# A change to a kernel

A Trainium2 kernel in Tile for eight cores. Each change is traced through the code before it is run; then its result is given, and at the end why.

## The inputs

From the reference program:

~~~python
kernel_name = 'mk_hybrid_d1_jaxref_r8_09c3fc'
~~~

The reference program's inputs, by name, type and shape, before any split over the cores:

~~~text
L0_attn_a_x: bfloat16 [8, 1024, 128]
L0_attn_a_ln_g: bfloat16 [128]
L0_attn_a_ln_b: bfloat16 [128]
L0_attn_a_in_w: bfloat16 [512, 128]
L0_attn_a_conv_w: bfloat16 [256, 1, 4]
L0_attn_a_conv_b: bfloat16 [256]
L0_attn_a_xproj_w: bfloat16 [33, 256]
L0_attn_a_dt_w: bfloat16 [256, 1]
L0_attn_a_dt_b: bfloat16 [256]
L0_attn_a_A_log: bfloat16 [16]
L0_attn_a_D: bfloat16 [256]
L0_attn_a_out_w: bfloat16 [128, 256]
L0_attn_b_Wqkv: bfloat16 [128, 128]
L0_attn_b_temp: bfloat16 [16, 1]
L0_attn_b_Wout: bfloat16 [128, 128]
L0_attn_b_bout: bfloat16 [128]
L0_ffn_router_w: bfloat16 [8, 128]
L0_ffn_w1: bfloat16 [8, 128, 256]
L0_ffn_w2: bfloat16 [8, 256, 128]
~~~

## The kernel

This version passes the check below. Parts that the changes do not touch are left out, as marked.

~~~python
import math
from contextlib import ExitStack
from concourse import mybir
from concourse.masks import make_identity
from concourse.kernels.custom_comms.mesh import tile_mesh_allgather_device
BF = mybir.dt.bfloat16
F32 = mybir.dt.float32
ALU = mybir.AluOpType
ACT = mybir.ActivationFunctionType
AX = mybir.AxisListType
ET = mybir.EngineType
P = 128
S = 1024
NB = 8
DI = 256
NS = 16
NE = 8
NH = 16
CH = 512
CB = 4
# ... lines 21 to 33 stand in the diff
    V, A, G, T = nc.vector, nc.scalar, nc.gpsimd, nc.tensor
    out = outs[0]
    I = {k.replace("L0_", ""): v[tuple(slice(None) for _ in v.shape)] for k, v in ins.items()}
    with ExitStack() as es:
        cst = es.enter_context(tc.sbuf_pool(name="cst", bufs=1))
        wk = es.enter_context(tc.sbuf_pool(name="wk", bufs=2))
        sm = es.enter_context(tc.sbuf_pool(name="sm", bufs=3))
        ps_es = ExitStack()
        pb = ps_es.enter_context(tc.psum_pool(name="pb", bufs=2))
        pm = ps_es.enter_context(tc.psum_pool(name="pm", bufs=3))
        py = ps_es.enter_context(tc.psum_pool(name="py", bufs=2))
        po = ps_es.enter_context(tc.psum_pool(name="po", bufs=1))
        ss = ps_es.enter_context(tc.sbuf_pool(name="ss", bufs=1))
        mmpool = [pm]
        def ct(shape, dt, name):
            return cst.tile(shape, dt, name=name)
        def st(shape, dt, name):
            return ss.tile(shape, dt, name=name)
# ... lines 52 to 58 stand in the diff
        xpw = ct([33, DI], BF, "xpw")
        dtw = ct([1, DI], BF, "dtw")
        alog = ct([P, NS], BF, "alog")
        outw = ct([P, DI], BF, "outw")
        rw = ct([NE, P], BF, "rw")
        w1 = ct([P, NE, DI], BF, "w1")
        w2 = ct([P, NE, 2, P], BF, "w2")
        wqkv = ct([P, P], BF, "wqkv")
        wout = ct([P, P], BF, "wout")
        bout = ct([P, P], BF, "bout")
        tempb = ct([P, NH], BF, "tempb")
        prm = ct([P, 8], BF, "prm")
# ... lines 71 to 84 stand in the diff
        ldp(nc.sync, "attn_a_D", 6, 2)
        nc.sync.dma_start(out=inw[:, 2:4, :], in_=iv[:, 2:4, :])
        nc.sync.dma_start(out=outw[:], in_=I["attn_a_out_w"])
        def late_loads():
            nc.sync.dma_start(out=rw[:], in_=I["ffn_router_w"])
            nc.sync.dma_start(out=w1[:], in_=I["ffn_w1"].rearrange("e c f -> c e f"))
            nc.sync.dma_start(out=w2[:], in_=I["ffn_w2"].rearrange("e (h f) d -> f e h d", f=P))
            nc.sync.dma_start(out=wqkv[:], in_=I["attn_b_Wqkv"])
            nc.sync.dma_start(out=wout[:], in_=I["attn_b_Wout"])
            nc.sync.dma_start(out=bout[:], in_=I["attn_b_bout"].rearrange("(o n) -> o n", o=1).to_broadcast([P, P]))
            nc.sync.dma_start(out=tempb[:], in_=I["attn_b_temp"].rearrange("h o -> o h").to_broadcast([P, NH]), allow_slow_non_contiguous=True)
        A.preload_act_table_set("silu_and_others")
        ident = ct([P, P], BF, "ident")
# ... lines 98 to 100 left out
        mhalf = ct([P, 8], F32, "mhalf")
        G.memset(mhalf[:], -0.5)
        G.tensor_copy(prmf[:, 0:2], prm[:, 0:2])
        lng, lnb = prmf[:, 0:1], prmf[:, 1:2]
        convb, dtb, dsk = prmf[:, 2:4], prmf[:, 4:6], prmf[:, 6:8]
        xnT = st([P, 4 + S], BF, "xnT")
        V.memset(xnT[:, 0:4], 0.0)
        zero = ct([P, CH], BF, "zero")
        V.memset(zero[:], 0.0)
        def warm(n):
            for _ in range(n):
                ps = py.tile([P, CH], F32, name="acc", tag="acc")
                T.matmul(ps[:], zero[:, 0:P], zero[:], start=True, stop=True)
        warm(9)
        def ln_stats(src, nb, tag):
            st_ = sm.tile([P, nb, 6], F32, name="st" + tag, tag="st" + tag)
            for b in range(nb):
                V.bn_stats(st_[:, b, :], src(b))
            mean = sm.tile([P, nb], F32, name="mean" + tag, tag="mean" + tag)
            var = sm.tile([P, nb], F32, name="var" + tag, tag="var" + tag)
            d = sm.tile([P, nb], F32, name="d" + tag, tag="d" + tag)
            V.tensor_tensor(d[:], st_[:, :, 1], st_[:, :, 4], ALU.subtract)
            V.tensor_tensor(var[:], st_[:, :, 2], st_[:, :, 5], ALU.add)
            V.tensor_tensor(mean[:], st_[:, :, 1], st_[:, :, 4], ALU.add)
            V.scalar_tensor_tensor(d[:], d[:], 0.25, d[:], ALU.mult, ALU.mult)
            V.tensor_scalar(mean[:], mean[:], 0.5, None, ALU.mult)
            V.scalar_tensor_tensor(var[:], var[:], 1.0 / P, d[:], ALU.mult, ALU.add)
            return mean, var
# ... lines 129 to 132 left out
        res = ct([P, NB, P], F32, "res")
        xn = st([P, NB, P], BF, "xn")
        lnst = {}
        def ln_a(c):
            mean, var = ln_stats(lambda b: x_sb[:, c, b, :], CB, f"a{c}")
            vv = ct([P, 2, CB], F32, f"vv{c}")
            V.tensor_scalar(vv[:, 1, :], var[:], 1.0 + EPS, EPS * EPS, ALU.mult, ALU.add)
            V.tensor_scalar(vv[:, 0, :], var[:], EPS, None, ALU.add)
            G.tensor_tensor(vv[:, 1, :], vv[:, 1, :], mhalf[:, 0:CB], ALU.pow)
            lnst[c] = (mean, vv)
        def ln_r1(c):
            mean, vv = lnst[c]
            G.tensor_tensor(vv[:, 0, :], vv[:, 0, :], mhalf[:, 0:CB], ALU.pow)
        def ln_apply(c):
            mean, vv = lnst[c]
# ... lines 148 to 162 stand in the diff
            G.tensor_tensor(mr1[c][:], mean[:], vv[:, 0, :], ALU.mult)
        def res_part(c):
            for b in range(CB):
                V.tensor_scalar(res[:, c * CB + b, :], x_sb[:, c, b, :], r1p[c][:, b : b + 1], mr1[c][:, b : b + 1], ALU.mult, ALU.subtract)
        ln_a(0)
        wsc = st([P, 2, 4, P], BF, "wsc")
        wt = st([P, 2, 4, P], BF, "wt")
        for h in range(2):
            for k in range(4):
                V.tensor_scalar(wsc[:, h, k, :], inw[:, h, :], convw[:, h, k : k + 1], None, ALU.mult)
        wps = []
        for h in range(2):
            ps = mm([P, 4, P], BF)
# ... lines 176 to 185 left out
        psx = po.tile([P, 4, P], BF, name="macc", tag="macc")
        for h in range(2):
            T.transpose(psx[:, h, 0:33], xpw[:, h * P : (h + 1) * P], ident[0:33, 0:33])
        psw = py.tile([P, 2, DI], F32, name="acc", tag="acc")
# ... lines 190 to 207 left out
        xs = st([P, 2, S], BF, "xs")
        sz = st([P, 2, S], BF, "sz")
        delta = st([P, 2, S], F32, "delta")
        cdram = nc.dram_tensor("c_scratch", [2, NS, CH], BF)
        BC = ct([P, NB, 32], F32, "BC")
# ... lines 213 to 215 left out
        owT = ct([P, 2, P], BF, "owT")
        wqT = ct([P, P], BF, "wqT")
        woT = ct([P, P], BF, "woT")
        rwT = ct([P, NE], BF, "rwT")
        diagD = ct([P, 2, P], BF, "diagD")
        hmask = ct([P, NH], BF, "hmask")
        us = {}
        def conv_mm(c, h):
            psf = mm([P, CH])
            for k in range(4):
# ... lines 226 to 233 stand in the diff
            A.activation(sz[:, h, c * CH : (c + 1) * CH], psf[:], ACT.Silu)
        def dt_part(c, h):
            cs = slice(c * CH, (c + 1) * CH)
            psf = mm([P, CH])
            for hh in range(2):
                T.matmul(psf[:], wdt[:, hh, h * P : (h + 1) * P], xs[:, hh, cs], start=(hh == 0), stop=(hh == 1))
            A.activation(delta[:, h, cs], psf[:], ACT.Softplus, bias=dtb[:, h : h + 1])
        def u_part(c, h, E):
            cs = slice(c * CH, (c + 1) * CH)
            if h == 0:
                us[c] = ss.tile([P, 2, CH], BF, name="u", tag="u", bufs=1)
            E.tensor_tensor(us[c][:, h, :], delta[:, h, cs], xs[:, h, cs], ALU.mult)
        def bc_part(c):
            cs = slice(c * CH, (c + 1) * CH)
            psf = mm([P, CB, 32])
            for j in range(CB):
# ... lines 250 to 256 stand in the diff
            for hh in range(2):
                T.matmul(psf[0:NS, :], xpT[:, hh, 17:33], xs[:, hh, cs], start=(hh == 0), stop=(hh == 1))
            copy(csb[:, c, :], psf[0:NS, :])
            nc.sync.dma_start(out=cdram[c], in_=csb[:, c, :])
        Cbs = {}
        def c_bcast(c, g):
            t = ss.tile([P, 4, CH], BF, name="Cb", tag="Cb", bufs=6)
            nc.sync.dma_start(out=t[:], in_=cdram[c : c + 1, g * 4 : (g + 1) * 4, :].to_broadcast([P, 4, CH]))
            Cbs[(c, g)] = t
        def ut_part(c, copy):
            ps = [mm([P, 2, DI], BF) for _ in range(2)]
# ... lines 268 to 273 left out
        def build_D(c, n):
            d = ss.tile([P, 2, CB, P], BF, name="Dt", tag="Dt", bufs=4)
            G.affine_select(
                out=d[:],
                in_=BC[:, c * CB : (c + 1) * CB, n : n + 2].rearrange("p b n -> p n b").unsqueeze(3).to_broadcast([P, 2, CB, P]),
                pattern=[[0, 2], [0, CB], [1, P]], compare_op=ALU.is_equal, fill=0.0, base=0, channel_multiplier=-1,
            )
            Dts[(c, n)] = d[:, 0]
            Dts[(c, n + 1)] = d[:, 1]
        for h in range(2):
            silu_xs(0, h)
        ln_apply(1)
        A.preload_act_table_set("softplus")
        bc_part(0)
# ... lines 288 to 293 stand in the diff
            c_bcast(0, g)
        late_loads()
        u_part(0, 0, V)
        u_part(0, 1, V)
        A.preload_act_table_set(SETE)
        ut_part(0, V.tensor_copy)
        G.tensor_copy(prmf[:, 6:8], prm[:, 6:8])
        def prep_a():
            ps = mm([P, 4, P], BF)
# ... lines 303 to 305 left out
        def prep_d():
            for h in range(2):
                G.affine_select(
                    out=diagD[:, h, :], in_=dsk[:, h : h + 1].to_broadcast([P, P]), pattern=[[1, P]],
                    compare_op=ALU.is_equal, fill=0.0, base=0, channel_multiplier=-1,
                )
        def prep_b():
            ps = mm([P, 4, P], BF)
            for h in range(2):
                T.transpose(ps[:, h, :], outw[:, h * P : (h + 1) * P], ident[:])
            T.transpose(ps[:, 2, :], wqkv[:], ident[:])
            T.transpose(ps[:, 3, :], wout[:], ident[:])
            ps2 = mm([P, NE], BF)
            T.transpose(ps2[:], rw[:], ident[0:NE, 0:NE])
            A.copy(owT[:], ps[:, 0:2])
            A.copy(wqT[:], ps[:, 2])
            A.copy(woT[:], ps[:, 3])
            A.copy(rwT[:], ps2[:])
        x1 = ct([P, NB, P], F32, "x1")
        x2 = ct([P, NB, P], F32, "x2")
# ... lines 326 to 333 stand in the diff
            A.activation(t[:], delta[:, :, c * CH : (c + 1) * CH], ACT.Exp, scale=negA[:, n : n + 1])
            dAs[(c, n)] = t
        def e_b(c, n):
            for h in range(2):
                bp = pb.tile([P, CH], F32, name="bp", tag="bp")
                for j in range(CB):
                    T.matmul(bp[:, j * P : (j + 1) * P], uT[:, c * CB + j, h * P : (h + 1) * P], Dts[(c, n)][:, j, :], start=True, stop=True)
                bps[(c, n, h)] = bp
        def e_scan(c, n):
            hs = ss.tile([P, 2, CH], BF, name="hs", tag="hs", bufs=6)
            hss[(c, n)] = hs
            for h in range(2):
                init = 0.0 if c == 0 else hlast[:, n, h : h + 1]
                V.tensor_tensor_scan(hs[:, h, :], dAs[(c, n)][:, h, :], bps[(c, n, h)][:], init, ALU.mult, ALU.add)
        def e_last(n):
            A.copy(hlast[:, n, :], hss[(0, n)][:, :, CH - 1])
        def e_cmul(c, n, E):
# ... lines 351 to 366 stand in the diff
            tps[(c, n)] = tp
        def e_tc(c, n):
            sc = ss.tile([P, CB, DI], BF, name="sc", tag="sc", bufs=2)
            for j in range(CB):
                A.activation(sc[:, j, :], tps[(c, n)][:, j, :], ACT.Copy, scale=BC[:, c * CB + j, 16 + n : 17 + n])
            scs[(c, n)] = sc
        def e_ta(c, n):
            for j in range(CB):
                for h in range(2):
                    T.matmul(ysd[(c, h)][:, j * P : (j + 1) * P], scs[(c, n)][:, j, h * P : (h + 1) * P], ident[:], start=False, stop=False, skip_group_check=True)
        for c in range(2):
            for n in range(NS):
# ... lines 379 to 387 left out
                at(g, lambda c=c, n=n: e_scan(c, n))
                if c == 0:
                    at(g + 1.1, lambda n=n: e_last(n))
                if n in (T0, T1)[c]:
                    at(g + 1.2, lambda c=c, n=n: e_tt(c, n))
# ... lines 393 to 408 stand in the diff
        at(5.35, lambda: dt_part(1, 0))
# ... lines 410 to 418 stand in the diff
        at(0.7, lambda: ln_r1(1))
# ... lines 420 to 513 stand in the diff
            for f in range(2):
                hp = mm([P, CH])
                T.matmul(hp[:], w1[:, e, f * P : (f + 1) * P], mo["xT"][:], start=True, stop=True)
# ... lines 517 to 525 stand in the diff
            oe = mm([P, CB, P])
            for j in range(CB):
                for f in range(2):
                    T.matmul(oe[:, j, :], gst[e][:, f, j * P : (j + 1) * P], w2[:, e, f, :], start=(f == 0), stop=(f == 1))
# ... lines 530 to 536 stand in the diff
                    A.activation(pe[:, j, :], mo[("oe", e)][:, j, :], ACT.Copy, scale=mo["wr"][:, j, e : e + 1])
            mo[("pe", e)] = pe
        def q_acc(e):
            T.matmul(mo["acc"][:].rearrange("p a b -> p (a b)"), ident[:], mo[("pe", e)][:].rearrange("p a b -> p (a b)"), start=(e == 0), stop=(e == NE - 1))
        def q_x2():
# ... lines 542 to 548 stand in the diff
        at(22.6, q_tp)
        at(23.0, q_xT)
        at(23.4, q_lg)
        at(24.05, q_top)
# ... lines 553 to 708 stand in the diff
~~~

## The check

Each version is built for the chip and then run in the instruction-level simulator with its race detector on. The run must end, and the outputs must be finite and agree with the reference within bounds. A version can fail by a data race, a semaphore race, a deadlock, NaN or inf, wrong values, a read of memory that it has not written, or a refusal by the build. The simulator fills memory that was never written with NaN and refuses most reads of bytes that still belong to an earlier tile. Tile gives a tile its slot at its first write; tiles of one tag take their slots in the order in which the code first writes them, while other ready work may be reordered; a deadlock over slots is found when the kernel is built.

## Change 1, to the kernel above

~~~diff
--- before.py
+++ after.py
@@ -21,13 +21,13 @@
 EPS = 1e-5
 SETE = "natural_log_exp_and_others"
 T0 = (0, 1, 6, 10)
-T1 = (5, 10)
+T1 = (5,)
 LA = 5
 WINDOWS = ((3.4, 5.6), (24.06, 28.0))
 def input_shard_spec():
     return {"L0_attn_a_x": (("core_a", "core_b", "hbm"), None, None)}
 def kernel(tc, ins, outs):
-    with tc.manual_schedule(engines={ET.Activation, ET.PE, ET.DVE, ET.Pool}):
+    with tc.manual_schedule(engines={ET.Activation, ET.PE}):
         _body(tc, ins, outs)
 def _body(tc, ins, outs):
     nc = tc.nc
@@ -52,7 +52,8 @@
         def mm(shape, dt=F32):
             return mmpool[0].tile(shape, dt, name="mm", tag="mm")
         x_sb = ct([P, 2, CB, P], BF, "x_sb")
-        xv = I["attn_a_x"][0].rearrange("(c p j) d -> p c j d", c=2, p=P)
+        xdst = x_sb[:].rearrange("p c (u j) d -> p c u j d", u=2)
+        xv = I["attn_a_x"][0].rearrange("(c u p j) d -> p c u j d", c=2, u=2, p=P)
         inw = st([P, 4, P], BF, "inw")
         iv = I["attn_a_in_w"].rearrange("(k p) c -> p k c", p=P)
         convw = ct([P, 2, 4], BF, "convw")
@@ -71,14 +72,14 @@
         prmf = ct([P, 8], F32, "prmf")
         def ldp(eng, key, o, n):
             eng.dma_start(out=prm[:, o : o + n], in_=I[key].rearrange("(h p) -> p h", p=P), allow_slow_non_contiguous=True)
-        nc.sync.dma_start(out=x_sb[:, 0], in_=xv[:, 0])
+        nc.sync.dma_start(out=xdst[:, 0], in_=xv[:, 0])
         nc.scalar.dma_start(out=convw[:], in_=I["attn_a_conv_w"].rearrange("(h p) o k -> p h (o k)", p=P))
         nc.sync.dma_start(out=inw[:, 0:2, :], in_=iv[:, 0:2, :])
         nc.sync.dma_start(out=xpw[:], in_=I["attn_a_xproj_w"])
         nc.scalar.dma_start(out=dtw[:], in_=I["attn_a_dt_w"].rearrange("d o -> o d"), allow_slow_non_contiguous=True)
         ldp(nc.sync, "attn_a_ln_g", 0, 1)
         ldp(nc.scalar, "attn_a_ln_b", 1, 1)
-        nc.sync.dma_start(out=x_sb[:, 1], in_=xv[:, 1])
+        nc.sync.dma_start(out=xdst[:, 1], in_=xv[:, 1])
         ldp(nc.scalar, "attn_a_conv_b", 2, 2)
         ldp(nc.scalar, "attn_a_dt_b", 4, 2)
         nc.sync.dma_start(out=alog[:], in_=I["attn_a_A_log"].rearrange("(o n) -> o n", o=1).to_broadcast([P, NS]))
@@ -148,15 +149,16 @@
             for b in range(CB):
                 V.tensor_scalar(xn[:, c * CB + b, :], x_sb[:, c, b, :], mean[:, b : b + 1], vv[:, 1, b : b + 1], ALU.subtract, ALU.mult)
         def ln_tp(c, split):
-            ps = mm([P, CB, P], BF)
+            ps = mm([P, CB, P], BF) if split else po.tile([P, CB, P], BF, name="macc", tag="macc")
             for b in range(CB):
                 T.transpose(ps[:, b, :], xn[:, c * CB + b, :], ident[:])
-            ov = xnT[:, 4 + c * CH : 4 + (c + 1) * CH].rearrange("q (p j) -> q j p", j=CB)
+            ov = xnT[:, 4 + c * CH : 4 + (c + 1) * CH].rearrange("q (u p j) -> q u j p", u=2, j=2)
+            iv_ = ps[:].rearrange("q (u j) p -> q u j p", u=2)
+            V.tensor_scalar(ov[:, 0], iv_[:, 0], lng, lnb, ALU.mult, ALU.add)
             if split:
-                V.tensor_scalar(ov[:, :, 0:64], ps[:, :, 0:64], lng, lnb, ALU.mult, ALU.add)
-                A.activation(ov[:, :, 64:P], ps[:, :, 64:P], ACT.Identity, scale=lng, bias=lnb)
+                A.activation(ov[:, 1], iv_[:, 1], ACT.Identity, scale=lng, bias=lnb)
             else:
-                V.tensor_scalar(ov, ps[:], lng, lnb, ALU.mult, ALU.add)
+                V.tensor_scalar(ov[:, 1], iv_[:, 1], lng, lnb, ALU.mult, ALU.add)
         def res_pre(c):
             mean, vv = lnst[c]
             G.tensor_scalar(r1p[c][:], vv[:, 0, :], 1.0, None, ALU.add)
@@ -226,8 +228,9 @@
                 o = 1 + k + c * CH
                 T.matmul(psf[:], wt[:, h, k, :], xnT[:, o : o + CH], start=(k == 0), stop=(k == 3))
             return psf
-        def silu_xs(c, h):
-            A.activation(xs[:, h, c * CH : (c + 1) * CH], conv_mm(c, h)[:], ACT.Silu, bias=convb[:, h : h + 1])
+        def silu_xs(c, h, psf=None):
+            psf = conv_mm(c, h) if psf is None else psf
+            A.activation(xs[:, h, c * CH : (c + 1) * CH], psf[:], ACT.Silu, bias=convb[:, h : h + 1])
         def z_silu(c, h):
             psf = mm([P, CH])
             T.matmul(psf[:], wz[:, h, :], xnT[:, 4 + c * CH : 4 + (c + 1) * CH], start=True, stop=True)
@@ -250,7 +253,10 @@
                 b = c * CB + j
                 for hh in range(2):
                     T.matmul(psf[:, j, :], xs[:, hh, b * P : (b + 1) * P], xpT[:, hh, 1:33], start=(hh == 0), stop=(hh == 1))
-            V.tensor_copy(BC[:, c * CB : (c + 1) * CB, :], psf[:])
+            if c == 0:
+                V.tensor_copy(BC[:, 0:CB, :], psf[:])
+            else:
+                at(9.05, lambda: V.tensor_copy(BC[:, CB:NB, :], psf[:]))
         def c_rows(c, copy):
             cs = slice(c * CH, (c + 1) * CH)
             psf = py.tile([P, CH], F32, name="acc", tag="acc") if c == 0 else mm([P, CH])
@@ -288,6 +294,7 @@
         c_rows(0, V.tensor_copy)
         for h in range(2):
             dt_part(0, h)
+        ln_tp(1, False)
         build_D(0, 0)
         build_D(0, 2)
         for g in range(4):
@@ -326,8 +333,10 @@
         x2b = ct([P, NB, P], F32, "x2b")
         hlast = st([P, NS, 2], BF, "hlast")
         ev = []
+        seq = [0]
         def at(key, fn):
-            ev.append((key, len(ev), fn))
+            seq[0] += 1
+            ev.append((key, seq[0], fn))
         dAs, bps, hss, prs, tps, scs, ysd, mo = {}, {}, {}, {}, {}, {}, {}, {}
         def e_exp(c, n):
             t = ss.tile([P, 2, CH], F32, name="dA", tag="dA", bufs=7)
@@ -351,16 +360,27 @@
             pr = ss.tile([P, 2, CH], BF, name="pr", tag="pr", bufs=4)
             E.tensor_tensor(pr[:], hss[(c, n)][:], Cbs[(c, n // 4)][:, n % 4, :].unsqueeze(1).to_broadcast([P, 2, CH]), ALU.mult)
             prs[(c, n)] = pr
+        def e_fin(n):
+            for m in sorted(k[1] for k in prs if k[0] == 1 and k not in accd):
+                e_acc(1, m)
+            pr = ss.tile([P, 2, CH], BF, name="pr", tag="pr", bufs=4)
+            for h in range(2):
+                V.tensor_tensor(pr[:, h, :], hss[(1, n)][:, h, :], Cbs[(1, n // 4)][:, n % 4, :], ALU.mult)
+                T.matmul(ysd[(1, h)][:], ident[:], pr[:, h, :], start=False, stop=True, skip_group_check=True)
+        accd = set()
         def e_acc(c, n):
-            for h in range(2):
-                T.matmul(ysd[(c, h)][:], ident[:], prs[(c, n)][:, h, :], start=False, stop=(n == NS - 1), skip_group_check=True)
+            if (c, n) in accd:
+                return
+            accd.add((c, n))
+            for h in range(2):
+                T.matmul(ysd[(c, h)][:], ident[:], prs[(c, n)][:, h, :], start=False, stop=(c == 0 and n == NS - 1), skip_group_check=True)
         def e_ystart(c):
             for h in range(2):
                 yps = py.tile([P, CH], F32, name="acc", tag="acc")
                 T.matmul(yps[:], diagD[:, h, :], xs[:, h, c * CH : (c + 1) * CH], start=True, stop=False, skip_group_check=True)
                 ysd[(c, h)] = yps
         def e_tt(c, n):
-            tp = mm([P, CB, DI], BF)
+            tp = po.tile([P, CB, DI], BF, name="macc", tag="macc")
             for j in range(CB):
                 for h in range(2):
                     T.transpose(tp[:, j, h * P : (h + 1) * P], hss[(c, n)][:, h, j * P : (j + 1) * P], ident[:])
@@ -393,16 +413,21 @@
                     at(g + 2.0, lambda c=c, n=n: e_tc(c, n))
                     at(g + 3.2, lambda c=c, n=n: e_ta(c, n))
                 else:
-                    last = c == 1 and n >= NS - 2
-                    at(g + (1.5 if last else 1.1), lambda c=c, n=n, E=(V if last else G): e_cmul(c, n, E))
-                    at(g + (2.0 if last else 3.4), lambda c=c, n=n: e_acc(c, n))
+                    last = c == 1 and n == NS - 1
+                    if last:
+                        at(g + 1.3, lambda: e_fin(NS - 1))
+                    else:
+                        at(g + 1.1, lambda c=c, n=n: e_cmul(c, n, G))
+                        at(g + 3.4, lambda c=c, n=n: e_acc(c, n))
         at(0.3, prep_a)
         at(0.5, prep_d)
         at(1.5, lambda: e_ystart(0))
-        at(1.2, lambda: ln_tp(1, False))
         at(3.4, lambda: A.preload_act_table_set("silu_and_others"))
-        at(3.5, lambda: silu_xs(1, 0))
-        at(3.9, lambda: silu_xs(1, 1))
+        cps = {}
+        at(2.3, lambda: cps.update({0: conv_mm(1, 0)}))
+        at(3.3, lambda: cps.update({1: conv_mm(1, 1)}))
+        at(3.5, lambda: silu_xs(1, 0, cps[0]))
+        at(3.9, lambda: silu_xs(1, 1, cps[1]))
         for i, (c, h) in enumerate(((0, 0), (0, 1), (1, 0), (1, 1))):
             at(4.3 + 0.25 * i, lambda c=c, h=h: z_silu(c, h))
         at(5.3, lambda: A.preload_act_table_set("softplus"))
@@ -410,9 +435,9 @@
         at(5.4, lambda: dt_part(1, 1))
         at(5.5, lambda: A.preload_act_table_set(SETE))
         at(7.6, lambda: bc_part(1))
-        at(7.7, lambda: c_rows(1, A.copy))
+        at(8.4, lambda: c_rows(1, A.copy))
         for g in range(4):
-            at(7.8, lambda g=g: c_bcast(1, g))
+            at(8.5, lambda g=g: c_bcast(1, g))
         at(8.2, lambda: u_part(1, 0, G))
         at(8.3, lambda: u_part(1, 1, G))
         at(10.2, lambda: ut_part(1, A.copy))
@@ -420,94 +445,97 @@
         at(0.75, lambda: res_pre(1))
         at(9.6, lambda: res_part(1))
         at(11.5, prep_b)
-        def p_yg(c):
-            mo["yg"] = []
-            for h in range(2):
-                yg = wk.tile([P, CH], BF, name="yg", tag="yg")
-                V.tensor_tensor(yg[:], ysd[(c, h)][:], sz[:, h, c * CH : (c + 1) * CH], ALU.mult)
-                mo["yg"].append(yg)
-        def p_out(c):
-            psf = mm([P, CB, P])
-            for j in range(CB):
-                for h in range(2):
-                    T.matmul(psf[:, j, :], mo["yg"][h][:].rearrange("q (p j) -> q j p", j=CB)[:, j, :], owT[:, h, :], start=(h == 0), stop=(h == 1))
-            mo["out"] = psf
-        def p_x1(c):
-            V.tensor_tensor(x1[:, c * CB : (c + 1) * CB, :], mo["out"][:], res[:, c * CB : (c + 1) * CB, :], ALU.add)
-        def l_stats(src, b0, tag):
-            return ln_stats(lambda b: src[:, b0 + b, :], CB, tag)
-        def l_pow(var, E):
-            r = sm.tile([P, CB], F32, name="r", tag="r")
+        ygd = {}
+        def p_yg(c, u0, nu):
+            for h in range(2):
+                if (c, h) not in ygd:
+                    ygd[(c, h)] = wk.tile([P, CH], BF, name="yg", tag="yg", bufs=4)
+                sl = slice(u0 * 256, (u0 + nu) * 256)
+                V.tensor_tensor(ygd[(c, h)][:, sl], ysd[(c, h)][:, sl], sz[:, h, c * CH + u0 * 256 : c * CH + (u0 + nu) * 256], ALU.mult)
+        def p_out(c, u0, nu, psf):
+            for i in range(nu):
+                for j in range(2):
+                    for h in range(2):
+                        yv = ygd[(c, h)][:, (u0 + i) * 256 : (u0 + i + 1) * 256].rearrange("q (p j) -> q j p", j=2)
+                        T.matmul(psf[:, 2 * i + j, :], yv[:, j, :], owT[:, h, :], start=(h == 0), stop=(h == 1))
+            return psf
+        def p_x1(c, u0, nu, psf):
+            b0 = c * CB + 2 * u0
+            V.tensor_tensor(x1[:, b0 : b0 + 2 * nu, :], psf[:], res[:, b0 : b0 + 2 * nu, :], ALU.add)
+        def l_stats(src, b0, nb):
+            return ln_stats(lambda b: src[:, b0 + b, :], nb, f"m{nb}")
+        def l_pow(var, nb, E):
+            r = sm.tile([P, nb], F32, name=f"r{nb}", tag=f"r{nb}")
             if E is A:
                 rsqrt_act(r[:], var[:])
             else:
-                E.tensor_scalar(var[:], var[:], EPS, None, ALU.add)
-                E.tensor_tensor(r[:], var[:], mhalf[:, 0:CB], ALU.pow)
+                V.tensor_scalar(var[:], var[:], EPS, None, ALU.add)
+                G.tensor_tensor(r[:], var[:], mhalf[:, 0:nb], ALU.pow)
             return r
-        def l_apply(src, b0, mean, r, E):
-            xb = wk.tile([P, CB, P], BF, name="xb", tag="xb")
+        def l_apply(src, b0, nb, mean, r, E):
+            xb = wk.tile([P, nb, P], BF, name=f"xb{nb}", tag=f"xb{nb}")
             if E is A:
-                nm = sm.tile([P, CB], F32, name="nm", tag="nm")
+                nm = sm.tile([P, nb], F32, name=f"nm{nb}", tag=f"nm{nb}")
                 V.scalar_tensor_tensor(nm[:], mean[:], -1.0, r[:], ALU.mult, ALU.mult)
-            for j in range(CB):
+            for j in range(nb):
                 if E is A:
                     A.activation(xb[:, j, :], src[:, b0 + j, :], ACT.Identity, scale=r[:, j : j + 1], bias=nm[:, j : j + 1])
                 else:
-                    V.tensor_scalar(xb[:, j, :], src[:, b0 + j, :], mean[:, j : j + 1], r[:, j : j + 1], ALU.subtract, ALU.mult)
+                    E.tensor_scalar(xb[:, j, :], src[:, b0 + j, :], mean[:, j : j + 1], r[:, j : j + 1], ALU.subtract, ALU.mult)
             return xb
-        def l_tp(xb):
-            ps = mm([P, CB, P], BF)
-            for j in range(CB):
+        def l_tp(xb, nb, ps):
+            for j in range(nb):
                 T.transpose(ps[:, j, :], xb[:, j, :], ident[:])
             return ps
-        def r_logits(xT):
-            lg = mm([P, CB, NE])
-            for j in range(CB):
+        def r_logits(xT, nb, lg):
+            for j in range(nb):
                 T.matmul(lg[:, j, :], xT[:, j * P : (j + 1) * P], rwT[:], start=True, stop=True)
             return lg
-        def r_top(lg):
-            l = sm.tile([P, CB, NE], F32, name="l", tag="l")
+        def r_top(lg, nb):
+            l = sm.tile([P, nb, NE], F32, name=f"l{nb}", tag=f"l{nb}")
             V.tensor_copy(l[:], lg[:])
-            m8 = sm.tile([P, CB, NE], F32, name="m8", tag="m8")
-            for j in range(CB):
+            m8 = sm.tile([P, nb, NE], F32, name=f"m8{nb}", tag=f"m8{nb}")
+            for j in range(nb):
                 V.max(m8[:, j, :], l[:, j, :])
-            dd = sm.tile([P, CB], F32, name="dd", tag="dd")
+            dd = sm.tile([P, nb], F32, name=f"dd{nb}", tag=f"dd{nb}")
             V.tensor_tensor(dd[:], m8[:, :, 0], m8[:, :, 1], ALU.subtract)
-            tp = sm.tile([P, CB, NE], F32, name="tp", tag="tp")
-            V.tensor_tensor(tp[:], l[:], m8[:, :, 0:1].to_broadcast([P, CB, NE]), ALU.is_ge)
-            V.tensor_tensor(l[:], l[:], m8[:, :, 1:2].to_broadcast([P, CB, NE]), ALU.is_ge)
+            tp = sm.tile([P, nb, NE], F32, name=f"tp{nb}", tag=f"tp{nb}")
+            V.tensor_tensor(tp[:], l[:], m8[:, :, 0:1].to_broadcast([P, nb, NE]), ALU.is_ge)
+            V.tensor_tensor(l[:], l[:], m8[:, :, 1:2].to_broadcast([P, nb, NE]), ALU.is_ge)
             return l, tp, dd
-        def r_tanh(dd):
-            th = sm.tile([P, CB], F32, name="th", tag="th")
+        def r_tanh(dd, nb):
+            th = sm.tile([P, nb], F32, name=f"th{nb}", tag=f"th{nb}")
             A.activation(th[:], dd[:], ACT.Tanh, scale=0.5)
             return th
-        def r_wr(l, tp, th):
-            wr = sm.tile([P, CB, NE], F32, name="wr", tag="wr")
-            w2_ = sm.tile([P, CB], F32, name="w2_", tag="w2_")
+        def r_wr(l, tp, th, nb):
+            wr = sm.tile([P, nb, NE], F32, name=f"wr{nb}", tag=f"wr{nb}")
+            w2_ = sm.tile([P, nb], F32, name=f"w2_{nb}", tag=f"w2_{nb}")
             V.tensor_scalar(w2_[:], th[:], -0.5, 0.5, ALU.mult, ALU.add)
-            V.tensor_tensor(tp[:], tp[:], th[:].unsqueeze(2).to_broadcast([P, CB, NE]), ALU.mult)
-            V.tensor_tensor(l[:], l[:], w2_[:].unsqueeze(2).to_broadcast([P, CB, NE]), ALU.mult)
+            V.tensor_tensor(tp[:], tp[:], th[:].unsqueeze(2).to_broadcast([P, nb, NE]), ALU.mult)
+            V.tensor_tensor(l[:], l[:], w2_[:].unsqueeze(2).to_broadcast([P, nb, NE]), ALU.mult)
             V.tensor_tensor(wr[:], tp[:], l[:], ALU.add)
             return wr
         SETG = "gelu_and_others"
         def q_yg():
-            p_yg(0)
+            p_yg(0, 0, 2)
+        def q_out():
+            mo["out"] = p_out(0, 0, 2, mm([P, CB, P]))
         def q_stats():
-            p_x1(0)
-            mo["st"] = l_stats(x1, 0, "m")
+            p_x1(0, 0, 2, mo["out"])
+            mo["st"] = l_stats(x1, 0, CB)
         def q_r():
-            mo["r"] = l_pow(mo["st"][1], A)
+            mo["r"] = l_pow(mo["st"][1], CB, A)
         def q_apply():
-            mo["xb"] = l_apply(x1, 0, mo["st"][0], mo["r"], A)
+            mo["xb"] = l_apply(x1, 0, CB, mo["st"][0], mo["r"], A)
         def q_tp():
-            mo["ps"] = l_tp(mo["xb"])
+            mo["ps"] = l_tp(mo["xb"], CB, mm([P, CB, P], BF))
         def q_xT():
             mo["xT"] = wk.tile([P, CH], BF, name="xT", tag="xT")
             A.copy(mo["xT"][:], mo["ps"][:].rearrange("p a b -> p (a b)"))
         def q_lg():
-            mo["lg"] = r_logits(mo["xT"])
+            mo["lg"] = r_logits(mo["xT"], CB, mm([P, CB, NE]))
         def q_top():
-            mo["top"] = r_top(mo["lg"])
+            mo["top"] = r_top(mo["lg"], CB)
         gst = {}
         def q_gelu(e):
             g = ss.tile([P, 2, CH], BF, name="gst", tag="gst", bufs=NE)
@@ -517,9 +545,9 @@
                 A.activation(g[:, f, :], hp[:], ACT.Gelu)
             gst[e] = g
         def q_tanh():
-            mo["th"] = r_tanh(mo["top"][2])
+            mo["th"] = r_tanh(mo["top"][2], CB)
         def q_wr():
-            mo["wr"] = r_wr(mo["top"][0], mo["top"][1], mo["th"])
+            mo["wr"] = r_wr(mo["top"][0], mo["top"][1], mo["th"], CB)
         def q_oe(e):
             if e == 0:
                 mo["acc"] = po.tile([P, CB, P], F32, name="macc", tag="macc")
@@ -530,7 +558,7 @@
             mo[("oe", e)] = oe
         def q_w(e):
             pe = wk.tile([P, CB, P], BF, name="pe", tag="pe", bufs=3)
-            if e % 2:
+            if e % 4 == 3:
                 V.tensor_tensor(pe[:], mo[("oe", e)][:], mo["wr"][:, :, e : e + 1].to_broadcast([P, CB, P]), ALU.mult)
             else:
                 for j in range(CB):
@@ -542,7 +570,7 @@
             V.tensor_tensor(x2[:, 0:CB, :], mo["acc"][:], x1[:, 0:CB, :], ALU.add)
         at(18.95, q_yg)
         at(18.96, lambda: e_ystart(1))
-        at(19.6, lambda: p_out(0))
+        at(19.6, q_out)
         at(20.1, q_stats)
         at(21.2, q_r)
         at(22.0, q_apply)
@@ -553,156 +581,254 @@
         at(24.06, lambda: A.preload_act_table_set(SETG))
         for e in range(NE):
             at(24.1 + 0.45 * e, lambda e=e: q_gelu(e))
-        at(27.8, q_tanh)
+        at(25.3, q_tanh)
         at(27.9, lambda: A.preload_act_table_set(SETE))
-        at(27.95, q_wr)
+        at(26.9, q_wr)
         for e in range(NE):
             at(26.8 + 0.5 * e, lambda e=e: q_oe(e))
             at(28.0 + 0.5 * e, lambda e=e: q_w(e))
             at(28.9 + 0.5 * e, lambda e=e: q_acc(e))
-        at(32.9, q_x2)
-        for key, _, fn in sorted(ev, key=lambda t: t[:2]):
-            fn()
-        p_yg(1)
-        p_out(1)
-        p_x1(1)
+        at(32.85, q_x2)
+        def run():
+            while ev:
+                i = min(range(len(ev)), key=lambda k: ev[k][:2])
+                ev.pop(i)[2]()
+        run()
+        for u in range(2):
+            p_yg(1, u, 1)
+        out1 = [p_out(1, u, 1, mm([P, 2, P])) for u in range(2)]
+        p_x1(1, 0, 1, out1[0])
+        st1 = {2: l_stats(x1, 4, 2)}
+        p_x1(1, 1, 1, out1[1])
         ps_es.close()
         late = es.enter_context(tc.sbuf_pool(name="late", bufs=1, reuse_waits="tile"))
-        pm2 = es.enter_context(tc.psum_pool(name="pm2", bufs=2, reuse_waits="tile"))
+        pm2 = es.enter_context(tc.psum_pool(name="pm2", bufs=1, reuse_waits="tile"))
         ph = es.enter_context(tc.psum_pool(name="ph", bufs=2, reuse_waits="tile"))
         poe = es.enter_context(tc.psum_pool(name="poe", bufs=2, reuse_waits="tile"))
+        pac = es.enter_context(tc.psum_pool(name="pac", bufs=1, reuse_waits="tile"))
         mmpool[0] = pm2
         def lt(shape, dt, name):
             return late.tile(shape, dt, name=name)
-        def ln_full(src, b0, dst, E):
-            mean, var = l_stats(src, b0, "m")
-            r = l_pow(var, E)
-            xb = l_apply(src, b0, mean, r, V)
-            ps = l_tp(xb)
-            V.tensor_copy(dst, ps[:].rearrange("p a b -> p (a b)"))
-        def moe_front(src, c, E):
-            xT = wk.tile([P, CH], BF, name="xT", tag="xT")
-            ln_full(src, c * CB, xT[:], E)
-            return xT
-        def moe_experts(xT, src, accs, dsts, hook=None):
-            lg = r_logits(xT)
-            hps = {}
-            def hp_mm(e):
-                hp = ph.tile([P, 2, CH], F32, name="hp", tag="hp")
-                for f in range(2):
-                    T.matmul(hp[:, f, :], w1[:, e, f * P : (f + 1) * P], xT[:], start=True, stop=True)
-                hps[e] = hp
-            hp_mm(0)
-            top = r_top(lg)
-            wr = None
-            for e in range(NE):
-                if e + 1 < NE:
-                    hp_mm(e + 1)
-                g = wk.tile([P, 2, CH], BF, name="g", tag="g", bufs=3)
-                A.activation(g[:], hps[e][:], ACT.Gelu)
-                if e == 0:
-                    th = r_tanh(top[2])
-                    wr = r_wr(top[0], top[1], th)
-                oe = poe.tile([P, CB, P], F32, name="oe", tag="oe")
-                for j in range(CB):
-                    for f in range(2):
-                        T.matmul(oe[:, j, :], g[:, f, j * P : (j + 1) * P], w2[:, e, f, :], start=(f == 0), stop=(f == 1))
-                for j in range(CB):
-                    prev = src[:, j, :] if e == 0 else accs[:, j, :]
-                    dst = dsts[:, j, :] if e == NE - 1 else accs[:, j, :]
-                    V.scalar_tensor_tensor(dst, oe[:, j, :], wr[:, j, e : e + 1], prev, ALU.mult, ALU.add)
-                if hook:
-                    hook(e)
+        def oeb(shape, dt=F32):
+            return poe.tile(shape, dt, name="oe", tag="oe")
+        def hpb(shape, dt=F32):
+            return ph.tile(shape, dt, name="hp", tag="hp")
+        x3 = lt([P, NB, P], F32, "x3")
         aT = lt([P, S], BF, "aT")
         w_sb = lt([P, S], BF, "w_sb")
         wsq = lt([P, S], BF, "wsq")
-        nsq = lt([P, 2], F32, "nsq")
-        x3 = lt([P, NB, P], F32, "x3")
+        wsqT = lt([P, NB, P + 1], BF, "wsqT")
+        nsq = lt([P, 4], F32, "nsq")
         Mh = lt([P, NH], BF, "Mh")
-        def attn_pre(c, E):
-            cs = slice(c * CH, (c + 1) * CH)
-            ln_full(x2, c * CB, aT[:, cs], E)
-            psf = mm([P, CH])
-            T.matmul(psf[:], wqT[:], aT[:, cs], start=True, stop=True)
-            A.activation(wsq[:, cs], psf[:], ACT.Square, accum_out=nsq[:, c : c + 1])
-            V.tensor_copy(w_sb[:, cs], psf[:])
-            G.tensor_tensor(x2b[:, c * CB : (c + 1) * CB, :], x2[:, c * CB : (c + 1) * CB, :], bout[:].unsqueeze(1).to_broadcast([P, CB, P]), ALU.add)
-        xT = moe_front(x1, 1, A)
-        A.preload_act_table_set(SETG)
-        def hook1(e):
-            if e == 1:
-                G.memset(hmask[:], 1.0)
-                G.affine_select(out=hmask[:], in_=hmask[:], pattern=[[-8, NH]], compare_op=ALU.is_ge, fill=0.0, base=0, channel_multiplier=1)
-                G.affine_select(out=hmask[:], in_=hmask[:], pattern=[[8, NH]], compare_op=ALU.is_ge, fill=0.0, base=7, channel_multiplier=-1)
-                G.tensor_tensor(Mh[:], hmask[:], tempb[:], ALU.mult)
-            if e == 3:
-                attn_pre(0, G)
-        moe_experts(xT, x1[:, CB:NB, :], x2[:, CB:NB, :], x2[:, CB:NB, :], hook1)
-        A.preload_act_table_set(SETE)
-        attn_pre(1, A)
+        hm16 = lt([NH, P], BF, "hm16")
+        ones16 = lt([NH, 1], BF, "ones16")
+        def warm2(n):
+            for _ in range(n):
+                ps = oeb([P, CH])
+                T.matmul(ps[:], zero[:, 0:P], zero[:], start=True, stop=True)
+        class Seg:
+            pass
+        pfin = [0.0]
+        def front(src, b0, nb, t, RE, AE, CE, stats=None):
+            s = Seg()
+            s.src, s.b0, s.nb = src, b0, nb
+            s.t = t
+            def f1():
+                s.mean, s.var = l_stats(src, b0, nb) if stats is None else stats
+            def f2():
+                s.r = l_pow(s.var, nb, RE)
+            def f3():
+                s.xb = l_apply(src, b0, nb, s.mean, s.r, AE)
+            def f4():
+                s.ps = l_tp(s.xb, nb, mm([P, nb, P], BF))
+            def f5():
+                s.xT = wk.tile([P, nb * P], BF, name=f"xT{nb}", tag=f"xT{nb}") if not hasattr(s, "dst") else None
+                d = s.xT[:] if s.xT is not None else s.dst
+                f = s.ps[:].rearrange("p a b -> p (a b)")
+                (A.copy if CE is A else V.tensor_copy)(d, f)
+            k = nb / 2
+            at(t, f1)
+            t2 = t + 0.35 * k + 0.7
+            at(t2, f2)
+            t3 = t2 + (0.8 if RE is A else 1.0)
+            at(t3, f3)
+            t4 = t3 + (0.7 if AE is V else 1.6) * k
+            at(t4, f4)
+            t5 = t4 + 0.5
+            at(t5, f5)
+            s.tx = t5 + 0.35 + 0.15 * k
+            return s
+        def experts(s, t, dst, fin=None):
+            nb = s.nb
+            st = 0.56 * nb / 2
+            hps, gg, oes, pes = {}, {}, {}, {}
+            def lgm():
+                s.lg = r_logits(s.xT, nb, mm([P, nb, NE]))
+            def top():
+                s.top = r_top(s.lg, nb)
+            def tanh():
+                s.th = r_tanh(s.top[2], nb)
+            def wr():
+                s.wr = r_wr(s.top[0], s.top[1], s.th, nb)
+            def hp_(e):
+                hps[e] = hpb([P, 2, nb * P])
+                for f in range(2):
+                    T.matmul(hps[e][:, f, :], w1[:, e, f * P : (f + 1) * P], s.xT[:], start=True, stop=True)
+            def gelu_(e):
+                gg[e] = wk.tile([P, 2, nb * P], BF, name=f"g{nb}", tag=f"g{nb}", bufs=3)
+                A.activation(gg[e][:], hps[e][:], ACT.Gelu)
+            def oe_(e):
+                oes[e] = oeb([P, nb, P])
+                for j in range(nb):
+                    for f in range(2):
+                        T.matmul(oes[e][:, j, :], gg[e][:, f, j * P : (j + 1) * P], w2[:, e, f, :], start=(f == 0), stop=(f == 1))
+            def pe_(e):
+                pes[e] = wk.tile([P, nb, P], BF, name=f"pe{nb}", tag=f"pe{nb}", bufs=3)
+                V.tensor_tensor(pes[e][:], oes[e][:], s.wr[:, :, e : e + 1].to_broadcast([P, nb, P]), ALU.mult)
+            def acc_(e):
+                if e == 0:
+                    s.acc = pac.tile([P, nb, P], F32, name="acc", tag="acc")
+                T.matmul(s.acc[:].rearrange("p a b -> p (a b)"), ident[:], pes[e][:].rearrange("p a b -> p (a b)"), start=(e == 0), stop=(e == NE - 1))
+            def final():
+                V.tensor_tensor(dst, s.acc[:], s.src[:, s.b0 : s.b0 + nb, :], ALU.add)
+                if fin:
+                    fin()
+            at(t, lgm)
+            at(t + 0.3, top)
+            t0 = t + 0.35
+            at(t0 + st * 1.6, tanh)
+            at(t0 + st * 1.7, wr)
+            for e in range(NE):
+                at(t + 0.02 + 0.01 * e if e < 2 else t0 + (e - 1) * st + 0.01, lambda e=e: hp_(e))
+                at(t0 + e * st, lambda e=e: gelu_(e))
+                at(t0 + (e + 1) * st + 0.02, lambda e=e: oe_(e))
+                at(t0 + (e + 2) * st - 0.05, lambda e=e: pe_(e))
+                at(max(t0 + (e + 2.7) * st, pfin[0] + 0.02 + 0.001 * e), lambda e=e: acc_(e))
+            pfin[0] = t0 + (NE + 1.75) * st
+            at(pfin[0], final)
+            s.te = t0 + NE * st
+        def attn_pre(b0, nb, t, RE, AE, CE, WE):
+            s = front(x2, b0, nb, t, RE, AE, CE)
+            cs = slice(b0 * P, (b0 + nb) * P)
+            s.dst = aT[:, cs]
+            def wmm():
+                s.w = mm([P, nb * P])
+                T.matmul(s.w[:], wqT[:], aT[:, cs], start=True, stop=True)
+            def wsq_():
+                A.activation(wsq[:, cs], s.w[:], ACT.Square, accum_out=nsq[:, b0 // 2 : b0 // 2 + 1])
+                (A.copy if WE is A else V.tensor_copy)(w_sb[:, cs], s.w[:])
+            def wtm():
+                s.wt = mm([P, nb, P])
+                for j in range(nb):
+                    T.matmul(s.wt[:, j, :], aT[:, (b0 + j) * P : (b0 + j + 1) * P], wqT[:], start=True, stop=True)
+            def wsqt_():
+                A.activation(wsqT[:, b0 : b0 + nb, 0:P], s.wt[:], ACT.Square)
+            def x2b_():
+                G.tensor_tensor(x2b[:, b0 : b0 + nb, :], x2[:, b0 : b0 + nb, :], bout[:].unsqueeze(1).to_broadcast([P, nb, P]), ALU.add)
+            at(s.tx, wmm)
+            at(s.tx + 0.3, wsq_)
+            at(s.tx + 0.7, wtm)
+            at(s.tx + 1.2, wsqt_)
+            at(s.tx + 1.5, x2b_)
+            return s
+        def masks():
+            G.memset(hmask[:], 1.0)
+            G.affine_select(out=hmask[:], in_=hmask[:], pattern=[[-8, NH]], compare_op=ALU.is_ge, fill=0.0, base=0, channel_multiplier=1)
+            G.affine_select(out=hmask[:], in_=hmask[:], pattern=[[8, NH]], compare_op=ALU.is_ge, fill=0.0, base=7, channel_multiplier=-1)
+            G.tensor_tensor(Mh[:], hmask[:], tempb[:], ALU.mult)
+            G.memset(hm16[:], 1.0)
+            G.affine_select(out=hm16[:], in_=hm16[:], pattern=[[1, P]], compare_op=ALU.is_ge, fill=0.0, base=0, channel_multiplier=-8)
+            G.affine_select(out=hm16[:], in_=hm16[:], pattern=[[-1, P]], compare_op=ALU.is_ge, fill=0.0, base=7, channel_multiplier=8)
+            G.memset(ones16[:], 1.0)
+            G.memset(wsqT[:, :, P : P + 1], 1.0)
+            G.memset(nsq[:], 0.0)
+        at(0.0, masks)
+        sA = front(x1, 4, 2, 0.0, A, V, V, stats=st1[2])
+        at(0.05, lambda: warm2(5))
+        sB = front(x1, 6, 2, 0.6, A, V, V)
+        at(sB.t + 1.9, lambda: A.preload_act_table_set(SETG))
+        experts(sA, sA.tx, x2[:, 4:6, :])
+        experts(sB, sA.te, x2[:, 6:8, :])
+        attn_pre(0, 4, sB.tx, G, G, A, A)
+        attn_pre(4, 2, sA.te + 1.6, G, G, A, A)
+        at(sB.te + 0.01, lambda: A.preload_act_table_set(SETE))
+        sD = attn_pre(6, 2, sB.te + 1.4, A, V, V, V)
+        at(sB.te + 2.0, lambda: warm2(6))
+        run()
         inv = lt([P, 1], F32, "inv")
-        V.tensor_tensor(inv[:], nsq[:, 0:1], nsq[:, 1:2], ALU.add)
+        V.tensor_reduce(inv[:], nsq[:], AX.X, ALU.add)
         V.tensor_scalar(inv[:], inv[:], 1e-24, None, ALU.max)
         V.reciprocal(inv[:], inv[:])
         V.tensor_scalar(Mh[:], Mh[:], inv[:], None, ALU.mult)
         lgp = mm([P, NB, NH])
         for b in range(NB):
             T.matmul(lgp[:, b, :], wsq[:, b * P : (b + 1) * P], Mh[:], start=True, stop=True)
-        mx = sm.tile([P, NB], F32, name="mx", tag="mx")
+        warm2(6)
+        mx = lt([P, NB], F32, "mx")
         V.tensor_reduce(mx[:], lgp[:], AX.X, ALU.max)
         pi = lt([P, NB, NH], F32, "pi")
         V.tensor_tensor(pi[:], lgp[:], mx[:].unsqueeze(2).to_broadcast([P, NB, NH]), ALU.subtract)
         A.activation(pi[:], pi[:], ACT.Exp)
+        A.preload_act_table_set(SETG)
         V.tensor_reduce(mx[:], pi[:], AX.X, ALU.add)
         V.reciprocal(mx[:], mx[:])
         pib = lt([P, NB, NH], BF, "pib")
         V.tensor_tensor(pib[:], pi[:], mx[:].unsqueeze(2).to_broadcast([P, NB, NH]), ALU.mult)
+        dps = mm([NH, P + 1])
+        for b in range(NB):
+            T.matmul(dps[:], pib[:, b, :], wsqT[:, b, :], start=(b == 0), stop=(b == NB - 1))
         pie = lt([P, NB, P], BF, "pie")
-        V.tensor_copy(pie[:].rearrange("p b (h d) -> p (b h) d", d=8), pib[:].rearrange("p b h -> p (b h)").unsqueeze(2).to_broadcast([P, NB * NH, 8]))
-        piT = lt([P, S], BF, "piT")
-        sp = lt([P, 2], F32, "sp")
+        wpi = lt([P, S], BF, "wpi")
+        pit = []
         for c in range(2):
-            cs = slice(c * CH, (c + 1) * CH)
-            psf = mm([P, CH])
+            V.tensor_copy(pie[:, c * CB : (c + 1) * CB, :].rearrange("p b (h d) -> p (b h) d", d=8), pib[:, c * CB : (c + 1) * CB, :].rearrange("p b h -> p (b h)").unsqueeze(2).to_broadcast([P, CB * NH, 8]))
+            ps = hpb([P, CH])
             for j in range(CB):
-                b = c * CB + j
-                T.matmul(psf[:, j * P : (j + 1) * P], pie[:, b, :], ident[:], start=True, stop=True)
-            A.activation(piT[:, cs], psf[:], ACT.Identity, accum_out=sp[:, c : c + 1])
-        dots = lt([P, 2], F32, "dots")
-        junk = lt([P, CH], BF, "junk")
-        wpi = lt([P, S], BF, "wpi")
-        for c in range(2):
-            cs = slice(c * CH, (c + 1) * CH)
-            V.scalar_tensor_tensor(junk[:], piT[:, cs], 1.0, wsq[:, cs], ALU.mult, ALU.mult, accum_out=dots[:, c : c + 1])
-            V.tensor_tensor(wpi[:, cs], w_sb[:, cs], piT[:, cs], ALU.mult)
-        spt = lt([P, 1], F32, "spt")
-        V.tensor_tensor(spt[:], sp[:, 0:1], sp[:, 1:2], ALU.add)
-        V.tensor_scalar(spt[:], spt[:], 1e-8, None, ALU.add)
+                T.matmul(ps[:, j * P : (j + 1) * P], pie[:, c * CB + j, :], ident[:], start=True, stop=True)
+            pit.append(ps)
+        spt = lt([NH, 1], F32, "spt")
+        V.tensor_scalar(spt[:], dps[:, P : P + 1], 1e-8, None, ALU.add)
         V.reciprocal(spt[:], spt[:])
-        at = lt([P, 1], F32, "at")
-        V.tensor_tensor(at[:], dots[:, 0:1], dots[:, 1:2], ALU.add)
-        V.tensor_scalar(at[:], at[:], spt[:], 1.0, ALU.mult, ALU.add)
-        V.reciprocal(at[:], at[:])
+        dm = lt([NH, P], BF, "dm")
+        V.scalar_tensor_tensor(dm[:], dps[:, 0:P], spt[:], hm16[:], ALU.mult, ALU.mult)
+        atp = mm([P, 1])
+        T.matmul(atp[:], dm[:], ones16[:], start=True, stop=True)
+        V.tensor_tensor(wpi[:, 0:CH], pit[0][:], w_sb[:, 0:CH], ALU.mult)
+        att = lt([P, 1], F32, "att")
+        V.tensor_scalar(att[:], atp[:], 1.0, None, ALU.add)
+        V.reciprocal(att[:], att[:])
         wos = lt([P, P], BF, "wos")
-        V.tensor_scalar(wos[:], woT[:], at[:], -1.0, ALU.mult, ALU.mult)
-        for c in range(2):
-            psf = mm([P, CB, P])
-            for j in range(CB):
-                b = c * CB + j
-                T.matmul(psf[:, j, :], wpi[:, b * P : (b + 1) * P], wos[:], start=True, stop=True)
-            V.tensor_tensor(x3[:, c * CB : (c + 1) * CB, :], psf[:], x2b[:, c * CB : (c + 1) * CB, :], ALU.add)
-        A.preload_act_table_set(SETG)
-        ov = out[:, :, :].rearrange("r (c p j) d -> p r c (j d)", c=2, p=P)
-        xTs = {0: moe_front(x3, 0, G)}
-        def hook2(e):
-            if e == 2:
-                xTs[1] = moe_front(x3, 1, G)
-        for c in range(2):
-            mine = lt([P, CB, P], BF, f"mine{c}")
-            moe_experts(xTs[c], x3[:, c * CB : (c + 1) * CB, :], x3[:, c * CB : (c + 1) * CB, :], mine[:], hook2 if c == 0 else None)
-            every = lt([P, 8, CB * P], BF, f"every{c}")
+        V.tensor_scalar(wos[:], woT[:], att[:], -1.0, ALU.mult, ALU.mult)
+        V.tensor_tensor(wpi[:, CH:S], pit[1][:], w_sb[:, CH:S], ALU.mult)
+        warm2(4)
+        ov = out[:, :, :].rearrange("r (u p j) d -> p r u (j d)", u=4, p=P)
+        def x3_seg(b0, nb, t):
+            def omm():
+                o3[b0] = hpb([P, nb, P])
+                for j in range(nb):
+                    T.matmul(o3[b0][:, j, :], wpi[:, (b0 + j) * P : (b0 + j + 1) * P], wos[:], start=True, stop=True)
+            def add():
+                V.tensor_tensor(x3[:, b0 : b0 + nb, :], o3[b0][:], x2b[:, b0 : b0 + nb, :], ALU.add)
+            at(t, omm)
+            at(t + 0.3, add)
+        o3 = {}
+        mines = {}
+        def gather(b0, nb):
+            every = lt([P, 8, nb * P], BF, f"every{b0}")
             tile_mesh_allgather_device(
-                tc, every[:], mine[:].rearrange("p a b -> p (a b)"), "R p f -> S p R f", replica_groups=[list(range(8))]
+                tc, every[:], mines[b0][:].rearrange("p a b -> p (a b)"), "R p f -> S p R f", replica_groups=[list(range(8))]
             )
             for r in range(0, 8, 4):
-                nc.sync.dma_start(out=ov[:, r : r + 4, c, :], in_=every[:, r : r + 4, :])
+                for u in range(nb // 2):
+                    nc.sync.dma_start(out=ov[:, r : r + 4, b0 // 2 + u, :], in_=every[:, r : r + 4, u * 256 : (u + 1) * 256])
+        pfin[0] = 0.0
+        segs = ((0, 2), (2, 4), (6, 2))
+        t = 0.0
+        te = None
+        for i, (b0, nb) in enumerate(segs):
+            x3_seg(b0, nb, (0.0, 0.7, 4.0)[i])
+            s = front(x3, b0, nb, (0.7, 2.2, 6.0)[i], G, V if i == 0 else G, V if i == 0 else A)
+            mines[b0] = lt([P, nb, P], BF, f"mine{b0}")
+            experts(s, max(s.tx, te or 0.0), mines[b0][:], lambda b0=b0, nb=nb: gather(b0, nb))
+            te = s.te
+        run()
~~~

### Trace

1. Hunks in order.
 - `T1=(5,)`; DVE and Pool leave the manual schedule.
 - `x_sb` loads through `xdst`, with token order (c u p j).
 - `ln_tp(1)` uses `po`/macc; `ov` and `iv_` are split by u.
 - `silu_xs` takes an early `psf`; the `bc_part(1)` copy is deferred to 9.05.
 - `ln_tp(1,False)` moves before the loop; `at` keeps a counter.
 - `e_fin` and `accd` are new; `e_tt` moves to macc.
 - The MoE helpers take `nb`; `yg` has bufs=4; tags gain a suffix.
 - `q_tanh`, `q_wr`, `q_w` and `q_x2` change times or engines.
 - The tail is rewritten: `pm2` 1, `ph` 2, `poe` 2, `pac` 1; `front`, `experts`, `attn_pre`, `wsqT`, `dps`, three gathers.

2. Token layout. Block b=2u+j, partition p holds token c*512+u*256+2p+j. `ov` is "q (u p j) -> q u j p", so xnT column 4+c*512+u*256+2p+j receives `ps[:,2u+j,p]`: time order is restored. On the way back, `yv` slices 256 columns as "(p j) -> j p" into `psf[:, 2*i+j]`, which matches `res` block c*4+2u+j. The output view is "(u p j)", u=4, and `every[:, r, u*256:...]` holds blocks b0+2u and b0+2u+1 at index b0//2+u. For b0=2, nb=4 the indices are 1 and 2. Together the three segments write u=0..3. The layout is consistent.

3. PSUM banks. Main part: pb 2 + pm 3 + py 2 + po 1 = 8. Tail: `hp` at nb=4 is 2*512*4 = 4096 bytes, two banks, times 2 = 4; `oe` 1*2; `mm` 1; `acc` 1; total 8. Each `hps[e][:, f, :]` at nb=4 fills one bank, and at nb=2 both halves sit in one bank with closed single matmuls. That fits exactly.

4. SBUF, since `wk` grows. `wk`: yg 4096, xb4 2048, xb2 1024, xT 2048, xT2 1024, xT4 2048, pe 3072, pe2 1536, pe4 3072, g2 3072, g4 6144 = 29184 bytes (previously about 15360). Printed `ss`: xnT 2080, inw 1024, xn, wsc and wt 6144, xs and sz 8192, delta 8192, u 2048, Cb 24576, Dt 8192, dA 28672, hs 12288, pr 8192, sc 4096, gst 16384, about 130100; uT and csb, declared out of sight, add about 6144. Printed `cst` is near 33500. With about 7 KiB for `sm` and unseen weights, the total is near 206000 of about 212992. Some declarations are left out, so the exact total cannot be formed; what is printed fits. `late` (about 40 KiB) replaces `ss`.

5. macc, one slot. psx, then `ln_tp(1)`, then the `e_tt` tiles. With the group key g=16c+n (the line defining g is left out; it agrees with `q_yg` at 18.95 following the last c=0 accumulation at 18.4), e_tt(0,0) is at 1.2, its `e_tc` at 2.0, and e_tt(0,1) at 2.2. e_tt(1,5) is at 22.2 and its tc at 23.0. `mo["acc"]` is named at 26.8 but first written by `q_acc(0)` at 28.9. Could PE block on a reader that needs later PE work? Every reader is ahead in ACT order, or is a V op depending only on earlier transposes. No cycle.

6. Main `mm`, three slots. conv_mm(1,0) at 2.3 is read at 3.5; conv_mm(1,1) at 3.3 is read at 3.9; `e_tt` no longer competes. Both read xnT, now written before the loop from `xn` made by `ln_apply(1)`. bc_part(1) holds a slot from 7.6 until the V copy at 9.05, and that copy needs nothing later on PE. Around 27: oe0, hp7a, hp7b, oe1, oe2 occupy freed slots, and oe3 at 28.3 takes oe0's slot after `q_w(0)` at 28.0. Closed.

7. Is BC[:,4:8] read before 9.05? e_tc(1,5) is at 23. The lines timing `build_D(1,0)` are left out. Two Dt tiles are prebuilt and four exist; the tile for group 16 reuses the one for groups 8 and 9, whose last `e_b` is at 8. That makes a request much before 9.05 unlikely, but it is not shown. Nothing printed reads it early.

8. `e_fin` at 32.3. prs(1,13) and prs(1,14) exist (cmul at 30.1 and 31.1), and their scheduled `e_acc` at 32.4 and 33.4 would come later. The flush emits both and `accd` makes the later calls empty. The transposed n=5 was added at 24.2. Then each half's product is accumulated with stop=True. `pr` has four slots: 12, 13, 14 and the final one. Nothing is counted twice or missed. ysd(0) still stops at n=15.

9. Main MoE. `q_tanh` 25.3 follows `q_top` 24.05 under SETG; `q_wr` 26.9 precedes `q_w(0)` 28.0; the acc at e=7 is at 32.4, before `q_x2` 32.85. Closed.

10. Tail, one `mm` slot.
 - sA: f4 2.55, f5 3.05, tx 3.55. sB: f4 3.15, f5 3.65, tx 4.15. experts(sA): lgm 3.55, so it is emitted before sB's f5 at 3.65. Is that a deadlock? lgm on PE waits for the V copy of sB.ps, which needs only PE transposes at 3.15; `top` at 3.85 comes after it on V. No cycle.
 - Later: lgm B 8.38/8.68, attn0 9.75/10.25, w 10.9/11.2, wt 11.6/12.1, 13.63/14.13, 14.63/14.93, 15.33/15.83, 17.16/17.66, 18.16/18.46, 18.86/19.36. No overlaps.

11. Expert rings. With st=0.56, hp_(2) at t0+0.57 follows gelu_(0) at t0; oe_(e+1) at t0+(e+2)st+0.02 follows pe_(e) at t0+(e+2)st-0.05. `pac`: A's last acc is at 9.33, final 9.36, B's first 10.24. In the last run, final 0 is at 10.26 and seg1's first acc 12.65; final 1 is at 20.55 and seg2's first acc is held to 20.57 by `pfin`. `pe2` has three slots: pe0 20.01, pe1 20.57, pe2 21.13, with acc0 20.57. The final `mm` pairs 3.45/3.95, 4.45/4.75, 7.8/8.3, 9.28/9.58, 9.65/10.15, 18.59/18.89 do not overlap.

12. Producers. x2[:,4:6] final 9.36 precedes attn at 9.98; x2[:,6:8] final 14.19 precedes 14.61. `nsq` columns 0, 2, 3 come from accum_out; column 1 keeps the memset zero. The `wsqT` ones column is set in `masks`. `s.dst` is set before `run()`. `Mh` is written in `masks` before its scaling.

13. Attention algebra. `dps[h,c]` sums pi times wsq over eight blocks; column 128 is the sum of pi. hm16 keeps c in 8h..8h+7, and `ones16` sums over h, giving dots/(sp+1e-8) per channel, as the old `at` did. pit0 and pit1 fill the two hp slots; x3's first hp tile waits for the V product, which precedes it.

14. Operands. GpSimd gets `tensor_scalar` on SBUF only and never PSUM. Each V op has at most one PSUM input, which the Trainium skill's PSUM page requires. PSUM writes are matmul or transpose outputs. The gathers use separate `mine` and `every` tiles; the library body is unseen.

15. Weighing: no printed line gives a cycle, an unwritten read or a wrong index. The riskiest access is sA's `lgm` on the single `mm` slot while sB.ps is live, closed by `f5` on V depending only on earlier PE work. Residual risk lies in SBUF space and the unseen `build_D` timing. The forecast is a pass.

Verdict before the run: it passes the check (chance of passing: 77 in 100).

### Result

The version passed the check.

## Why change 1 passed

A near version deadlocked:

~~~text
concourse.bass_interp.DeadlockException: Deadlock detected!
Tile acc_2487 (needed by I-2488, InstMatmult from kernel.py::690) is waiting for a slot of tag 'acc' (without tag= or offset=, a tile's tag is its name) of pool 'pac' (bufs=1); all of that tag's slots are held by acc_2338.
If the tiles on a line above must be live at the same time, raise bufs= for their tag or give some of them another tag.
Core 0, ins I-2489, InstMatmult from kernel.py::690 deadlocked waiting for instruction I-2488, InstMatmult from kernel.py::690 to start in instruction I-2489
[cut]
~~~

From that version to this one:

~~~diff
--- before.py
+++ after.py
@@ -28,5 +28,5 @@
     return {"L0_attn_a_x": (("core_a", "core_b", "hbm"), None, None)}
 def kernel(tc, ins, outs):
-    with tc.manual_schedule(engines={ET.Activation, ET.PE, ET.DVE, ET.Pool}):
+    with tc.manual_schedule(engines={ET.Activation, ET.PE}):
         _body(tc, ins, outs)
 def _body(tc, ins, outs):
@@ -629,4 +629,5 @@
         class Seg:
             pass
+        pfin = [0.0]
         def front(src, b0, nb, t, RE, AE, CE, stats=None):
             s = Seg()
@@ -703,6 +704,7 @@
                 at(t0 + (e + 1) * st + 0.02, lambda e=e: oe_(e))
                 at(t0 + (e + 2) * st - 0.05, lambda e=e: pe_(e))
-                at(t0 + (e + 2.7) * st, lambda e=e: acc_(e))
-            at(t0 + (NE + 2) * st, final)
+                at(max(t0 + (e + 2.7) * st, pfin[0] + 0.02 + 0.001 * e), lambda e=e: acc_(e))
+            pfin[0] = t0 + (NE + 1.75) * st
+            at(pfin[0], final)
             s.te = t0 + NE * st
         def attn_pre(b0, nb, t, RE, AE, CE, WE):
@@ -820,4 +822,5 @@
                 for u in range(nb // 2):
                     nc.sync.dma_start(out=ov[:, r : r + 4, b0 // 2 + u, :], in_=every[:, r : r + 4, u * 256 : (u + 1) * 256])
+        pfin[0] = 0.0
         segs = ((0, 2), (2, 4), (6, 2))
         t = 0.0
~~~

The easiest place to break is the single slot of tag `acc` in `pac`, shared by successive `experts` calls. PE is under `manual_schedule`, so its order is the order in which `run()` emits events. A new `acc` tile cannot take the slot until the old tile's readers are done.

The last two segments decide it. Segment 1 (nb=4, `st` 1.12) has t0 9.63 and `te` 18.59; segment 2 (`st` 0.56) has t0 18.94. Unclamped, segment 2's `acc_(0)` falls at 18.94+2.7*0.56 = 20.452. Segment 1's `acc_(7)` falls at 9.63+9.7*1.12 = 20.494, and its old `final` at 20.83. PE would then stand at the new tile's first write, ahead of the matmul that the old tile's release needs.

The message says that: acc_2487 waits for the slot held by acc_2338. Without the clamp this is the only adjacent pair of `experts` calls whose keys cross, so these are the two tiles. The other difference, DVE and Pool leaving the manual schedule, does not change PE's order.

In this version `pfin[0] = t0 + (NE + 1.75) * st` puts `final` at 20.55, and `max(..., pfin[0] + 0.02 + 0.001 * e)` moves `acc_(0)` to 20.57. The order becomes 20.494, 20.55, 20.57. The rule comes from the message, the manual order from the code. The pairs 9.36/10.242 and 10.26/12.654 have slack.

On a chip. No chip run of this version is shown, and a pass in the simulator leaves that open.

The trace in hindsight. The forecast was right. Step 11 decided it: its 20.55 and 20.57 recount correctly, though it did not give the unclamped 20.452 that makes the clamp necessary.

Step 15, "The riskiest access is sA's `lgm` on the single `mm` slot", is false: the near version broke on `pac`, where `acc_(0)` would precede `acc_(7)`. Step 4, "`late` (about 40 KiB)", is high: the tiles sum to about 36,600 bytes, near 36 KiB.

The other keys recounted in steps 8 to 10 hold. Step 4's hidden `ss` tiles, step 5's key g and step 7's `build_D(1, 0)` timing rested on left-out lines. The pass settles the doubts on space and on `BC` for this build.

To carry over. When successive segments of different length share a one-slot PSUM tag and PE order follows computed keys, compare the next segment's first write with the previous segment's last matmul and its reader, for every adjacent pair; a long segment followed by a short one is the tight case.
